# Rescheduling of the first routing part inside the attention loop: step slots on VectorE, the counts matmul, the gate exponential and the scatter start

A Trainium2 kernel in raw Bass, reviewed for correctness before it was run.

## The reference

~~~python
import numpy as np
import jax
import jax.numpy as jnp
def _softmax(x, axis=-1):
    return jax.nn.softmax(x, axis=axis)
def _gelu(x):
    return jax.nn.gelu(x, approximate=True)
def _silu(x):
    return jax.nn.silu(x)
def _sigmoid(x):
    return jax.nn.sigmoid(x)
def _layernorm(x, axis=-1, eps=1e-05):
    m = jnp.mean(x, axis=axis, keepdims=True)
    v = jnp.var(x, axis=axis, keepdims=True)
    return (x - m) / jnp.sqrt(v + eps)
def _scatter_add(tgt, idx, src, axis=0):
    return tgt.at[idx].add(src)
def _segment_sum(src, seg, n):
    return jax.ops.segment_sum(src, seg, n)
kernel_name = 'mk_seq_preln_d1_jaxref_r8_15c86d'
def setup_inputs(seed: int=0):
    np.random.seed(seed)
    _w = jnp.asarray
    def _L0_attn_setup():
        import jax, jax.numpy as jnp
        import numpy as np
        DIM = 128
        DIM_INNER = 192
        BATCH = 4
        SEQ = 512
        def log_g(x):
            return jnp.where(x >= 0, jnp.log(jax.nn.relu(x) + 0.5), -jax.nn.softplus(-x))
        def associative_scan_log(log_coeffs, log_values):
            a_star = jnp.cumsum(log_coeffs, axis=1)
            log_h0_plus_b = jax.lax.cumlogsumexp(log_values - a_star, axis=1)
            return a_star + log_h0_plus_b
        def _reference_tuple_inner(x, W_hg, b_hg, W_out, b_out, h0):
            seq_len = x.shape[1]
            hg = jnp.einsum('bsd,ed->bse', x, W_hg) + b_hg
            hidden, gate = jnp.split(hg, 2, axis=-1)
            log_coeffs = -jax.nn.softplus(gate)
            log_z = -jax.nn.softplus(-gate)
            log_values = log_z + log_g(hidden)
            prev_log_hidden = jnp.broadcast_to(log_g(h0)[None, None, :], (x.shape[0], 1, h0.shape[0]))
            log_values = jnp.concatenate([prev_log_hidden, log_values], axis=1)
            log_coeffs = jnp.pad(log_coeffs, ((0, 0), (1, 0), (0, 0)))
            log_out = associative_scan_log(log_coeffs, log_values)
            out = jnp.exp(log_out[:, -seq_len:])
            next_hidden = out[:, -1:]
            next_log_hidden = log_out[:, -1:]
            y = jnp.einsum('bsd,ed->bse', out, W_out) + b_out
            return (y, next_hidden, next_log_hidden)
        key = jax.random.key(seed)
        ks = jax.random.split(key, 6)
        s_in = 1.0 / np.sqrt(DIM)
        s_out = 1.0 / np.sqrt(DIM_INNER)
        return {'x': jax.random.normal(ks[0], (BATCH, SEQ, DIM), jnp.float32), 'W_hg': jax.random.normal(ks[1], (2 * DIM_INNER, DIM), jnp.float32) * s_in, 'b_hg': jnp.zeros((2 * DIM_INNER,), jnp.float32), 'W_out': jax.random.normal(ks[2], (DIM, DIM_INNER), jnp.float32) * s_out, 'b_out': jnp.zeros((DIM,), jnp.float32), 'h0': jax.random.normal(ks[3], (DIM_INNER,), jnp.float32)}
    _L0_attn_in = _L0_attn_setup()
    def _L0_ffn_setup():
        import jax, jax.numpy as jnp
        import numpy as np
        B, S, D, H, E, F, K = (2, 128, 128, 16, 8, 512, 2)
        EPS = 1e-05
        def _layernorm(x, g, b):
            mu = jnp.mean(x, axis=-1, keepdims=True)
            var = jnp.mean(jnp.square(x - mu), axis=-1, keepdims=True)
            return (x - mu) * jax.lax.rsqrt(var + EPS) * g + b
        key = jax.random.key(seed)
        ks = jax.random.split(key, 12)
        w = lambda k, shape: jax.random.normal(k, shape, dtype=jnp.float32) * 0.02
        return {'x': jax.random.normal(ks[0], (B, S, D), dtype=jnp.float32), 'ln1_g': jnp.ones((D,), jnp.float32), 'ln1_b': jnp.zeros((D,), jnp.float32), 'ln2_g': jnp.ones((D,), jnp.float32), 'ln2_b': jnp.zeros((D,), jnp.float32), 'Wq': w(ks[1], (D, D)), 'Wk': w(ks[2], (D, D)), 'Wv': w(ks[3], (D, D)), 'Wo': w(ks[4], (D, D)), 'Wg': w(ks[5], (D, E)), 'W1': w(ks[6], (E, D, F)), 'b1': jnp.zeros((E, F), jnp.float32), 'W2': w(ks[7], (E, F, D)), 'b2': jnp.zeros((E, D), jnp.float32)}
    _L0_ffn_in = _L0_ffn_setup()
    _d = {'L0_attn_x': _L0_attn_in['x'], 'L0_attn_W_hg': _L0_attn_in['W_hg'], 'L0_attn_b_hg': _L0_attn_in['b_hg'], 'L0_attn_W_out': _L0_attn_in['W_out'], 'L0_attn_b_out': _L0_attn_in['b_out'], 'L0_attn_h0': _L0_attn_in['h0'], 'L0_ffn_ln1_g': _L0_ffn_in['ln1_g'], 'L0_ffn_ln1_b': _L0_ffn_in['ln1_b'], 'L0_ffn_ln2_g': _L0_ffn_in['ln2_g'], 'L0_ffn_ln2_b': _L0_ffn_in['ln2_b'], 'L0_ffn_Wq': _L0_ffn_in['Wq'], 'L0_ffn_Wk': _L0_ffn_in['Wk'], 'L0_ffn_Wv': _L0_ffn_in['Wv'], 'L0_ffn_Wo': _L0_ffn_in['Wo'], 'L0_ffn_Wg': _L0_ffn_in['Wg'], 'L0_ffn_W1': _L0_ffn_in['W1'], 'L0_ffn_b1': _L0_ffn_in['b1'], 'L0_ffn_W2': _L0_ffn_in['W2'], 'L0_ffn_b2': _L0_ffn_in['b2']}
    _x0 = _d['L0_attn_x']
    _d['L0_attn_x'] = jax.random.normal(jax.random.fold_in(jax.random.key(seed), 1), (32, 256, 128), dtype=_x0.dtype)
    del _x0
    return _d
def reference(L0_attn_x, L0_attn_W_hg, L0_attn_b_hg, L0_attn_W_out, L0_attn_b_out, L0_attn_h0, L0_ffn_ln1_g, L0_ffn_ln1_b, L0_ffn_ln2_g, L0_ffn_ln2_b, L0_ffn_Wq, L0_ffn_Wk, L0_ffn_Wv, L0_ffn_Wo, L0_ffn_Wg, L0_ffn_W1, L0_ffn_b1, L0_ffn_W2, L0_ffn_b2):
    def _L0_attn_ref(x, W_hg, b_hg, W_out, b_out, h0):
        import jax, jax.numpy as jnp
        import numpy as np
        DIM = 128
        DIM_INNER = 192
        BATCH = 4
        SEQ = 512
        def log_g(x):
            return jnp.where(x >= 0, jnp.log(jax.nn.relu(x) + 0.5), -jax.nn.softplus(-x))
        def associative_scan_log(log_coeffs, log_values):
            a_star = jnp.cumsum(log_coeffs, axis=1)
            log_h0_plus_b = jax.lax.cumlogsumexp(log_values - a_star, axis=1)
            return a_star + log_h0_plus_b
        def _reference_tuple_inner(x, W_hg, b_hg, W_out, b_out, h0):
            seq_len = x.shape[1]
            hg = jnp.einsum('bsd,ed->bse', x, W_hg) + b_hg
            hidden, gate = jnp.split(hg, 2, axis=-1)
            log_coeffs = -jax.nn.softplus(gate)
            log_z = -jax.nn.softplus(-gate)
            log_values = log_z + log_g(hidden)
            prev_log_hidden = jnp.broadcast_to(log_g(h0)[None, None, :], (x.shape[0], 1, h0.shape[0]))
            log_values = jnp.concatenate([prev_log_hidden, log_values], axis=1)
            log_coeffs = jnp.pad(log_coeffs, ((0, 0), (1, 0), (0, 0)))
            log_out = associative_scan_log(log_coeffs, log_values)
            out = jnp.exp(log_out[:, -seq_len:])
            next_hidden = out[:, -1:]
            next_log_hidden = log_out[:, -1:]
            y = jnp.einsum('bsd,ed->bse', out, W_out) + b_out
            return (y, next_hidden, next_log_hidden)
        return _reference_tuple_inner(x, W_hg, b_hg, W_out, b_out, h0)[0]
    def _L0_ffn_ref(x, ln1_g, ln1_b, ln2_g, ln2_b, Wq, Wk, Wv, Wo, Wg, W1, b1, W2, b2):
        import jax, jax.numpy as jnp
        import numpy as np
        B, S, D, H, E, F, K = (2, 128, 128, 16, 8, 512, 2)
        EPS = 1e-05
        def _layernorm(x, g, b):
            mu = jnp.mean(x, axis=-1, keepdims=True)
            var = jnp.mean(jnp.square(x - mu), axis=-1, keepdims=True)
            return (x - mu) * jax.lax.rsqrt(var + EPS) * g + b
        Bb, Ss, Dd = x.shape
        Dh = Dd // H
        h = _layernorm(x, ln1_g, ln1_b)
        q = (h @ Wq).reshape(Bb, Ss, H, Dh)
        k = (h @ Wk).reshape(Bb, Ss, H, Dh)
        v = (h @ Wv).reshape(Bb, Ss, H, Dh)
        scores = jnp.einsum('bqhd,bkhd->bhqk', q, k) / jnp.sqrt(jnp.float32(Dh))
        attn = jax.nn.softmax(scores, axis=-1)
        ctx = jnp.einsum('bhqk,bkhd->bqhd', attn, v).reshape(Bb, Ss, Dd)
        x = x + ctx @ Wo
        m = _layernorm(x, ln2_g, ln2_b)
        xt = m.reshape(-1, Dd)
        T = xt.shape[0]
        probs = jax.nn.softmax(xt @ Wg, axis=-1)
        wts, idx = jax.lax.top_k(probs, K)
        wts = wts / jnp.sum(wts, axis=-1, keepdims=True)
        h1 = jax.nn.gelu(jnp.einsum('td,edf->etf', xt, W1) + b1[:, None, :])
        ye = jnp.einsum('etf,efd->etd', h1, W2) + b2[:, None, :]
        sel = ye[idx, jnp.arange(T)[:, None], :]
        moe_out = jnp.sum(wts[..., None] * sel, axis=1).reshape(Bb, Ss, Dd)
        return x + moe_out
    x = L0_attn_x
    x = x + _L0_attn_ref(_layernorm(x, axis=-1), L0_attn_W_hg, L0_attn_b_hg, L0_attn_W_out, L0_attn_b_out, L0_attn_h0)
    x = x + _L0_ffn_ref(_layernorm(x, axis=-1), L0_ffn_ln1_g, L0_ffn_ln1_b, L0_ffn_ln2_g, L0_ffn_ln2_b, L0_ffn_Wq, L0_ffn_Wk, L0_ffn_Wv, L0_ffn_Wo, L0_ffn_Wg, L0_ffn_W1, L0_ffn_b1, L0_ffn_W2, L0_ffn_b2)
    return x
_drawn_inputs = setup_inputs
def setup_inputs(seed=0):
    import zlib
    import numpy as np
    out = dict(_drawn_inputs(seed))
    spreads = {'L0_attn_b_hg': (0.0, 0.1),
     'L0_attn_b_out': (0.0, 0.1),
     'L0_ffn_ln1_g': (1.0, 0.6),
     'L0_ffn_ln1_b': (0.0, 0.8),
     'L0_ffn_ln2_g': (1.0, 0.6),
     'L0_ffn_ln2_b': (0.0, 0.8),
     'L0_ffn_b1': (0.0, 0.8),
     'L0_ffn_b2': (0.0, 0.28)}
    factors = {'L0_attn_h0': 3.165,
     'L0_ffn_Wq': 8.0,
     'L0_ffn_Wk': 8.0,
     'L0_ffn_Wv': 3.4,
     'L0_ffn_Wo': 3.972,
     'L0_ffn_W1': 3.478,
     'L0_ffn_W2': 3.185}
    for name, (base, spread) in spreads.items():
        noise = np.random.default_rng([zlib.crc32(name.encode()), seed]).standard_normal(out[name].shape)
        drawn = base * np.exp(spread * noise) if base else spread * noise
        out[name] = jnp.asarray(drawn.astype(out[name].dtype))
    for name, factor in factors.items():
        out[name] = (out[name] * factor).astype(out[name].dtype)
    return out
~~~

## The kernel before

This version passed the check below.

Parts that the change does not touch are left out, as marked.

~~~python
from contextlib import ExitStack
import numpy as np
import concourse.bass as bass
from concourse import mybir
ALU = mybir.AluOpType
ACT = mybir.ActivationFunctionType
AX = mybir.AxisListType
F32 = mybir.dt.float32
F16 = mybir.dt.float16
I32 = mybir.dt.int32
U32 = mybir.dt.uint32
P = 128
D = 128
NB, SL = 32, 256
T = NB * SL
NT = T // P
NG = NT // 4
NO = NT // 8
DI = 192
HC = DI // 2
HK = 64
NCH = DI // HK
H, DH = 16, 8
NE, F = 8, 512
FC = F // P
BS = 256
SEQ0 = [0, 12, 24, NB]
NP = len(SEQ0) - 1
# ... lines 29 to 33 left out
NBLK = BLK0[-1]
HN = TILE0[1]
TAB0 = [0, 2 * SEQ0[1] * SL // BS - (NE - 1)] + BLK0[2:]
NTAB = max(t1 - t0 for t0, t1 in zip(TAB0, TAB0[1:]))
NCLEAR = -(-NBLK * BS // 512)
EPS = 1e-5
MUL = 32.0
BIG = 3.0e38
C_ID = 0
C_TRI = C_ID + P
C_KEY = C_TRI + P
C_END = C_KEY + NE
def constants():
# ... lines 47 to 52 left out
    edge[:, :, 1, :] = MUL
    return c, edge.reshape(4, -1), blocks
def layer_kernel(nc, x, w_hg, b_hg, w_out, b_out, h0, g1, be1, g2, be2, wq, wk, wv, wo, wg, w1, b1,
                 w2, b2, const, const_sel, const_blk, out):
    x_tok = x.rearrange("b (m p) d -> p (b m) d", p=P)
    out_tok = out.rearrange("b (m p) d -> p (b m) d", p=P)
    xs = nc.dram_tensor("expert_in", (NBLK * BS, 2 * D), F16, kind="Internal").ap()
    ys = nc.dram_tensor("expert_out", (NBLK * BS, D), F32, kind="Internal").ap()
    hl_dram = nc.dram_tensor("qk_parts", (NB, P, 4, SL), F16, kind="Internal").ap()
    ctx = ExitStack()
    with ctx:
        def sb(name, shape, dt=F32):
            return ctx.enter_context(nc.sbuf_tensor(name, shape, dt))
        def sem(name):
            return ctx.enter_context(nc.semaphore(name))
        bank = [ctx.enter_context(nc.psum_tensor(f"bank{k}", [P, 512], F32)) for k in range(8)]
# ... lines 69 to 72 left out
        X = sb("X", [P, NT, D])
        HT = sb("HT", [P, T])
        HTS = HT[:, :].bitcast(F16).rearrange("p (c t) -> p c t", c=2)
        MH = HT[:, :].rearrange("p (n d) -> p n d", d=D)
        V32 = MH
        MHL = HT[:, :].bitcast(F16).rearrange("p (n d) -> p n d", d=2 * D)
        Z = sb("Z", [P, NT, D])
# ... lines 80 to 101 left out
        QK = [sb(f"QK{s}", [P, 4, 2, SL], F16) for s in range(4)]
        VA = [sb(f"VA{s}", [P, 16, 64]) for s in range(2)]
        arena = sb("arena", [P, 8640])
        at = [0]
        def view(n, dt=F32):
# ... lines 107 to 109 left out
            assert at[0] <= 8640
            return v if dt == F32 else v.bitcast(dt)
        at[0] = 6976
        whg = view(2 * 2 * DI, F16).rearrange("p (a c) -> p a c", a=2)
# ... lines 114 to 118 left out
        def gate_view(k, s):
            return zflat[:, (3 * k + s) * 512:(3 * k + s + 1) * 512]
        zg, ag, sh, gv = ([gate_view(k, s) for s in range(3)] for k in range(4))
        whg_in = zflat[:, 6144:6144 + 2 * DI]
# ... lines 123 to 131 left out
        PT = [view(512) for _ in range(8)]
        CT = view(512).rearrange("p (a t) -> p a t", a=2)
# ... lines 134 to 136 left out
        CN = view(2 * D).rearrange("p (t d) -> p t d", t=2)
        CNT = view(SL)
# ... lines 139 to 141 left out
        MT = view(512)
        lgs = [view((t1 - t0) * NE) for t0, t1 in zip(TILE0, TILE0[1:])]
        key, oh1, oh2, l2, cum = (view(HN * NE) for _ in range(5))
        by_token = [view(HN) for _ in range(9)]
# ... lines 146 to 159 left out
        XT = [view(2 * BS, F16).rearrange("p (c t) -> p c t", c=2) for _ in range(4)]
        G32 = [view(FC * BS) for _ in range(2)]
        GH, GL = ([QK[s][:, 2 * k:2 * k + 2, :, :].rearrange("p a b t -> p (a b t)") for s in range(4)]
                  for k in range(2))
        YB = [view(2 * D).rearrange("p (h d) -> p h d", h=2) for _ in range(2)]
# ... lines 165 to 237 left out
        wo_done = sem("wo_done")
        x3_ready = sem("x3_ready")
        wst_in = [sem(f"wst_in{k}") for k in range(2)]
        wsplit = sem("wsplit")
# ... lines 242 to 246 left out
        xh5 = sem("xh5")
        norm_last = sem("norm_last")
        rs_last = sem("rs_last")
        lg_read = sem("lg_read")
        cnt_read = sem("cnt_read")
        xh5a = sem("xh5a")
        xh5d = sem("xh5d")
        tp5 = sem("tp5")
        mt_ready = sem("mt_ready")
        mh_ready = sem("mh_ready")
        base_ready = sem("base_ready")
        lg_done = sem("lg_done")
        tot_ready = sem("tot_ready")
        cnt_sum = sem("cnt_sum")
        dif_ready = sem("dif_ready")
        exp6 = sem("exp6")
        idx_ready = sem("idx_ready")
        tab_ready = sem("tab_ready")
        route_done = sem("route_done")
        scattered = [sem(f"scattered{k}") for k in range(NP)]
        xt_in = [sem(f"xt_in{k}") for k in range(4)]
        x7_ready = sem("x7_ready")
        hi5_ready = sem("hi5_ready")
        b1_done = sem("b1_done")
        b1_added = sem("b1_added")
        w1_own = sem("w1_own")
        id_ready = sem("id_ready")
        up_done = sem("up_done")
        gelu_done = sem("gelu_done")
        gl_ready = sem("gl_ready")
        down_done = sem("down_done")
        yb_ready = sem("yb_ready")
        yb_out = [sem(f"yb_out{k}") for k in range(2)]
        gat_in = [sem(f"gat_in{k}") for k in range(1 + NG - GRP0[1])]
        comb = sem("comb")
        o_out = [sem(f"o_out{k}") for k in range(2)]
        den_ready = sem("den_ready")
        gh_own = sem("gh_own")
        gh_act = sem("gh_act")
        cmb_own = sem("cmb_own")
        NPAR = 24
        ROUTE = [q + 4 for q in SEQ0[1:]]
        ROUTE0 = ROUTE[0]
        LAST = NO - 1
        def stats_at(b):
            return (b - 5) // 4 if b >= 5 and (b - 5) % 4 == 0 and (b - 5) // 4 < LAST else None
        def group_at(b):
            j, g = divmod(b, 4)
            return 2 * j + g if b >= 0 and g < 2 and j < LAST else None
        LEAD = 26
        def flat(ap):
            return ap.rearrange("p a d -> p (a d)")
        def tiles(buf, i):
            return buf[:, 4 * i:4 * i + 4, :]
        def octet(buf, j):
            return buf[:, 8 * j:8 * j + 8, :]
        def used(eng, sem_, n):
            if not isinstance(n, int) or n >= 1:
                eng.wait_ge(sem_, n)
        def part_of(tile):
            return sum(tile >= t for t in TILE0[1:-1])
        def blocks(eng, first, body, next_part=None):
            begin = TAB0[1] // 4 - 1 if next_part else 1
            for b in range(first, 4 * begin):
                if next_part and b == TAB0[1] - 7:
                    next_part(1)
                body(b, b % 4)
            end = NBLK // 4 - 2
            cuts = [(TAB0[2] - 7) // 4] if next_part else []
            for p, (r0, r1) in enumerate(zip([begin] + cuts, cuts + [end])):
                if p:
                    next_part(2)
                with eng.Fori(r0, r1) as r:
                    for q in range(4):
                        body(4 * r + q, q)
            for b in range(4 * end, NBLK):
                body(b, b % 4)
        def exists(b):
            return not isinstance(b, int) or 0 <= b < NBLK
        block = ctx.enter_context(nc.Block())
        @block.sync
        def _(sp):
            def load_x(j):
                sp.dma_start(octet(X, j), x_tok[:, 8 * j:8 * j + 8, :]).then_inc(x_in[j], 16)
            def par(dst, src):
# ... lines 332 to 436 left out
        def _(pool):
# ... lines 438 to 442 left out
            def scaled(dst, src, j, n, t):
                return nc.gpsimd.tensor_scalar(dst, src, rr[j % 2][:, n, t:t + 1], nmr[j % 2][:, n, t:t + 1],
                                               ALU.mult, ALU.add)
            def power1(j):
# ... lines 447 to 570 left out
            def moments5(j):
                T_, S_ = nc.gpsimd.tensor_tensor, nc.gpsimd.tensor_scalar
                pool.wait_ge(st5, j + 1)
                if j:
                    pool.wait_ge(xh5, 2 * j)
                small5(T_, ssum[:, :], mom[:, :, 1], mom[:, :, 4], ALU.add)
                small5(T_, sdif[:, :], mom[:, :, 1], mom[:, :, 4], ALU.subtract)
                small5(T_, sm2[:, :], mom[:, :, 2], mom[:, :, 5], ALU.add)
                pool.wait_ge(ln5_own, 7 * j + 3)
                small5(S_, mean[0][:, :], ssum[:, :], 0.5, 0.0, ALU.mult, ALU.add)
                small5(T_, sq[:, :], sdif[:, :], sdif[:, :], ALU.mult)
                pool.wait_ge(ln5_own, 7 * j + 5)
                small5(S_, sq[:, :], sq[:, :], D / 4.0, 0.0, ALU.mult, ALU.add)
                pool.wait_ge(ln5_own, 7 * j + 6)
                small5(T_, sq[:, :], sm2[:, :], sq[:, :], ALU.add)
                pool.wait_ge(ln5_own, 7 * j + 7)
                S_(vv[0][:, 0, :], sq[:, :], 1.0 / D, EPS, ALU.mult, ALU.add).then_inc(norm5, 1)
                pool.wait_ge(norm5, j + 1)
                T_(rr[0][:, 0, :], vv[0][:, 0, :], mhalf[:, 0, :], ALU.pow).then_inc(rs5, 1)
            def normed5(j, g):
                pool.wait_ge(rs5, j + 1)
                if j >= 2:
                    pool.wait_ge(tp5, 2 * j - 2)
                    pool.wait_ge(mh_ready, j - 1)
                for t in range(4 * g, 4 * g + 4):
                    last = nc.gpsimd.tensor_scalar(xh[j % 2][:, t, :], Z[:, 8 * j + t, :], mean[0][:, t:t + 1],
                                                   rr[0][:, 0, t:t + 1], ALU.subtract, ALU.mult)
                last.then_inc(xh5, 1)
            def hi5(j):
                pool.wait_ge(va_ready, 2 * (4 * j + 4))
                pool.wait_ge(xh5, 2 * j + 2)
                nc.gpsimd.tensor_copy(octet(MHL, j)[:, :, 0:D], xh[j % 2][:, :, :]).then_inc(hi5_ready, 1)
            def lo5(j):
                pool.wait_ge(hi5_ready, j + 1)
                nc.gpsimd.tensor_tensor(octet(MHL, j)[:, :, D:2 * D], xh[j % 2][:, :, :], octet(MHL, j)[:, :, 0:D],
                                        ALU.subtract).then_inc(mh_ready, 1)
            def base(j):
                nc.gpsimd.tensor_tensor(octet(X, j), octet(X, j), octet(Z, j), ALU.add).then_inc(base_ready, 1)
            def scatter(n, k):
                pool.indirect_dma_start(xs, bass.IndirectOffsetOnAxis(idx[:, k, n:n + 1], 0),
                                        MHL[:, n, :], None).then_inc(scattered[part_of(n)], 16)
            def scatter_step(i):
                return 16 * (ROUTE0 + 4) + i * 12 // 5
            sent = [0]
            def scatter_due(before):
                i = sent[0]
                if i < 2 * HN and scatter_step(i) < before:
                    if i == 0:
                        pool.wait_ge(mh_ready, OCT0[1])
                        pool.wait_ge(idx_ready, 1)
                    pool.wait_ge(st_done, min(scatter_step(i), 16 * NB - 1) + 1)
                    scatter(i // 2, i % 2)
                    sent[0] += 1
                    return True
                return False
            for b in range(2, NB + 1):
                if b < NB:
                    expand(b)
                if b - 2 < 2 * NE:
                    split_weight(b - 2)
                j, phase = divmod(b - 6, 4)
                due = 16 * b + 5
                if 0 <= j < LAST and phase == 0:
                    moments5(j)
                    scatter_due(due)
                    normed5(j, 0)
                    scatter_due(due)
                    normed5(j, 1)
                if 0 <= j < LAST and phase == 1:
                    hi5(j)
                    scatter_due(due)
                    lo5(j)
                if 0 <= j < LAST and phase == 2:
                    base(j)
                while scatter_due(due):
                    pass
            while scatter_due(32 * NB):
                pass
            for n in range(HN, NT):
                if n == HN + 8:
                    pool.wait_ge(norm_last, 1)
                    nc.gpsimd.tensor_tensor(rr[1][:, 0, :], vv[1][:, 0, :], mhalf[:, 0, :], ALU.pow)\
                        .then_inc(rs_last, 1)
                if n == HN + 12:
                    lo5(LAST)
# ... lines 656 to 661 left out
            pool.wait_ge(base_ready, NO)
            for p in range(NP):
                pool.wait_ge(scattered[p], 32 * (TILE0[p + 1] - TILE0[p]))
            for part in range(NP):
                for s in range(2):
                    pool.wait_ge(yb_out[s], 16 * ((BLK0[part + 1] + 1 - s) // 2))
# ... lines 668 to 674 left out
        def _(act):
            def copy(dst, src):
                return nc.scalar.activation(dst, src, ACT.Copy)
            def normed1(j):
                act.wait_ge(nmr1, j + 1)
# ... lines 680 to 705 left out
            def gates(u):
                s, c, k = u % 3, u % NCH, u % 2
                H_, G_ = bank[2 * k][:, :], bank[2 * k + 1][:, :]
# ... lines 709 to 747 left out
                if i >= 1:
                    parts3(i - 1)
            def exp_step(t):
                act.wait_ge(st_done, t + 1)
                if t >= 8:
                    act.wait_ge(pv_done, t // 4 - 1)
                nc.scalar.activation(PT[t % 8], bank[3 + t % 2][:, :], ACT.Exp, scale=DH ** -0.5)\
                    .then_inc(exp_done, 1)
            def max_evac(n):
                act.wait_ge(nmt_done, n + 1)
                if n >= 2:
                    act.wait_ge(nmt_in[(n - 2) % 4], 16 * ((n - 2) // 4 + 1))
                nc.scalar.activation(nmt[n % 2], bank[7][0:H, 0:SL], ACT.Copy, scale=1.0 / MUL)\
                    .then_inc(nmt_ready, 1)
            def ctx_evac(b):
                act.wait_ge(pv_done, 4 * b + 4)
                if b:
                    act.wait_ge(ctt_done, b)
                copy(CT, bank[5][:, :].rearrange("p (a t) -> p a t", a=2)).then_inc(ct_ready, 1)
            def cnt_evac(b):
                act.wait_ge(cnt_done, b + 1)
                nc.scalar.activation(CNT, bank[6][:, 0:SL], ACT.Identity, bias=bqkv[:, 2:3]).then_inc(cnt_ready, 1)
            def mt_evac(k):
                act.wait_ge(tp5, k + 1)
                if k:
                    act.wait_ge(lg_done, k)
                nc.scalar.activation(MT, bank[6][:, :], ACT.Identity, bias=aff[:, 3:4], scale=aff[:, 2:3])\
                    .then_inc(mt_ready, 1)
            def exp_gate(part):
                act.wait_ge(dif_ready, part + 1)
                n = TILE0[part + 1] - TILE0[part]
                nc.scalar.activation(w_2[:, 0:n], dif[:, 0:n], ACT.Exp).then_inc(exp6, 1)
            for s in range(2):
                act.wait_ge(hl_out[s], 16 * NG // 2)
            max_evac(0)
            for b in range(NB + 1):
                for c in range(16):
                    if b < NB:
                        exp_step(16 * b + c)
                    if c == 0 and group_at(b - 7) is not None:
                        mt_evac(group_at(b - 7))
                    for part in range(NP - 1):
                        if c == 2 and b == ROUTE[part] + 2:
                            exp_gate(part)
                    if b > 0 and c == 3:
                        ctx_evac(b - 1)
                    if b + 1 < NB and c == 9:
                        max_evac(b + 1)
                    if b > 0 and c == 10:
                        cnt_evac(b - 1)
            act.wait_ge(nmr5, 1)
            act.wait_ge(tp5, 2 * LAST - 2)
            act.wait_ge(mh_ready, LAST - 1)
            for t in range(4):
                last = nc.scalar.activation(xh[LAST % 2][:, t, :], Z[:, 8 * LAST + t, :], ACT.Identity,
                                            bias=nmr[1][:, 0, t:t + 1], scale=rr[1][:, 0, t:t + 1])
            last.then_inc(xh5a, 1)
            for g in range(2):
                act.wait_ge(tp5, 2 * LAST + g + 1)
                nc.scalar.activation(MT_last[g], bank[g][:, :], ACT.Identity, bias=aff[:, 3:4], scale=aff[:, 2:3])\
                    .then_inc(mt_ready, 1)
            act.wait_ge(xh5a, 1)
            act.wait_ge(xh5d, 1)
            copy(octet(MHL, LAST)[:, :, 0:D], xh[LAST % 2][:, :, :]).then_inc(hi5_ready, 1)
            exp_gate(NP - 1)
            act.wait_ge(tab_ready, 1)
            def gelu(b, q):
                s = q % 2
                e = act.value_load(blke[0:1, bass.ds(b, 1)], min_val=0, max_val=NE - 1)
                act.wait_ge(up_done, b + 1)
                used(act, gl_ready, b - 1)
                for c in range(FC):
                    last = nc.scalar.activation(G32[s][:, BS * c:BS * c + BS],
                                                bank[2 + 2 * s + c // 2][:, BS * (c % 2):BS * (c % 2) + BS],
                                                ACT.Gelu_apprx_tanh, bias=b1s[:, bass.ds(e * FC + c, 1)])
                last.then_inc(gelu_done, 1)
                used(act, down_done, b - 3)
                act.wait_ge(gelu_done, b + 1)
                copy(GH[q][:, 0:2 * BS], G32[s][:, 0:2 * BS]).then_inc(gh_act, 1)
            def experts(b, q):
                if exists(b + 2):
                    gelu(b + 2, (q + 2) % 4)
            blocks(act, -2, experts, next_part=lambda p: act.wait_ge(tab_ready, p + 1))
        @block.vector
        def _(dve):
            V = nc.vector
# ... lines 834 to 988 left out
            def ctx_add(b):
                dve.wait_ge(wo_done, b + 1)
                z2 = Z[:, 2 * b:2 * b + 2, :]
                V.tensor_tensor(z2, bank[7][:, 0:2 * D].rearrange("p (n d) -> p n d", d=D), z2, ALU.add)\
                    .then_inc(x3_ready, 1)
            def stat5(j, t):
                if t == 0:
                    dve.wait_ge(x3_ready, 4 * j + 4)
                    if j:
                        dve.wait_ge(norm5, j)
# ... lines 999 to 1010 left out
            def by_tile(v):
                return v.rearrange("p (n e) -> p n e", e=NE)
            def by_expert(v):
                return v.rearrange("p (e n) -> p e n", e=NE)
            def route(part):
                nt, nb = TILE0[part + 1] - TILE0[part], TAB0[part + 1] - TAB0[part]
# ... lines 1017 to 1021 left out
                of_blocks = slice(TAB0[part], TAB0[part + 1])
                sums = bank[4][:, 0:2 * NE] if part == NP - 1 else bank[7][:, 320:320 + 2 * NE]
                def over_e(v):
                    return v[:, :, None].broadcast_to([P, nt, NE])
                keys = cst[:, None, C_KEY:C_KEY + NE].broadcast_to([P, nt, NE])
                if part < NP - 1:
                    dve.wait_ge(lg_read, GRP0[part + 1])
                dve.wait_ge(ones_ready, 1)
# ... lines 1030 to 1054 left out
                dve.wait_ge(cnt_sum, part + 1)
                V.tensor_copy(cnts, sums).then_inc(cnt_read, 1)
                dve.wait_ge(cnt_read, part + 1)
                yield
                number, before = cnts[:, 0:NE], cnts[:, NE:2 * NE]
# ... lines 1060 to 1081 left out
                yield
                start = (0.0, endb[:, 2 * NE - 1:2 * NE], float(BLK0[NP - 1]))[part]
                step(V.tensor_tensor_scan(ends, ones[:, 0:ns], nblk[:, 0:ns], start, ALU.mult, ALU.add))
                yield
# ... lines 1086 to 1095 left out
                yield
                if part < NP - 1:
                    if part == 0:
                        step(V.tensor_scalar(rows, ends, float(BS), None, ALU.mult))
# ... lines 1100 to 1126 left out
                yield
                ends = (endb[0:1, 0:NE], endb[0:1, :], endl[0:1, :])[part]
                ne = 3 * NE if part == 1 else NE
                past = blkc[:, 0:nb * ne].rearrange("p (b e) -> p b e", e=ne)
                step(V.tensor_tensor(past, blkn[:, of_blocks, None].broadcast_to([1, nb, ne]),
                                     ends[:, None, :].broadcast_to([1, nb, ne]), ALU.is_ge))
                yield
                step(V.tensor_reduce(blkf[:, 0:nb], past, AX.X, ALU.add))
                yield
                if part == 1:
                    step(V.tensor_copy(blki[:, 0:nb], blkf[:, 0:nb]))
                    yield
                    V.tensor_scalar(blke[:, of_blocks], blki[:, 0:nb], NE - 1, None, ALU.bitwise_and)\
                        .then_inc(tab_ready, 1)
                else:
                    V.tensor_scalar(blke[:, of_blocks], blkf[:, 0:nb], float(NE - 1), None, ALU.min)\
                        .then_inc(tab_ready, 1)
                yield
                dve.wait_ge(exp6, part + 1)
                step(V.tensor_scalar(w_1, w_2, 1.0, None, ALU.add))
                yield
                step(V.reciprocal(wts[:, 0, of_tiles], w_1))
                yield
                V.tensor_tensor(wts[:, 1, of_tiles], w_2, wts[:, 0, of_tiles], ALU.mult).then_inc(route_done, 1)
                for done in (idx_ready, tab_ready, route_done):
                    dve.wait_ge(done, part + 1)
                yield
            routes = [route(part) for part in range(NP - 1)]
            for u in range(LEAD):
                max_chunk(u)
            for b in range(NB + 1):
                for c in range(16):
                    if 16 * b + c + LEAD < 16 * NB:
                        max_chunk(16 * b + c + LEAD)
                    if stats_at(b) is not None and c < 8:
                        stat5(stats_at(b), c)
                    if c == 5 and 2 <= b < 2 + NE:
                        if group_at(b - 7) is not None:
                            dve.wait_ge(lg_done, group_at(b - 7) + 1)
                        b1_add(b - 2)
                    if c == 6 and group_at(b - 7) is not None:
                        read_logits(group_at(b - 7))
                    for r0, rest in zip(ROUTE, routes):
                        if 16 * r0 + 6 <= 16 * b + c < 16 * r0 + 22 or 16 * r0 + 37 <= 16 * b + c < 16 * r0 + 78:
                            next(rest, None)
                            if 16 * b + c + LEAD >= 16 * NB:
                                next(rest, None)
                    if b > 0 and c == 6:
                        ctx_norm(b - 1)
                    if b > 0 and c == 13:
                        ctx_add(b - 1)
            for rest in routes:
                for _ in rest:
                    pass
            s = LAST % 2
            dve.wait_ge(x3_ready, NB)
            dve.wait_ge(norm5, LAST)
            stats(LAST, Z)
            moments(LAST, norm_last)
            dve.wait_ge(rs_last, 1)
            V.scalar_tensor_tensor(nmr[s][:, 0, :], mean[s][:, :], -1.0, rr[s][:, 0, :], ALU.mult, ALU.mult)\
                .then_inc(nmr5, 1)
            dve.wait_ge(tp5, 2 * LAST - 2)
            dve.wait_ge(mh_ready, LAST - 1)
            for t in range(4, 8):
                last = V.tensor_scalar(xh[s][:, t, :], Z[:, 8 * LAST + t, :], mean[s][:, t:t + 1],
                                       rr[s][:, 0, t:t + 1], ALU.subtract, ALU.mult)
            last.then_inc(xh5d, 1)
            dve.wait_ge(lg_done, 2 * NO)
            step(V.tensor_copy(lgs[NP - 1][:, -8 * NE:], bank[2][:, 0:8 * NE]))
            dve.wait_ge(lg_read, 2 * LAST)
            for _ in route(NP - 1):
                pass
            def split(b, q):
                dve.wait_ge(gelu_done, b + 1)
                used(dve, down_done, b - 3)
                V.tensor_copy(GH[q][:, 2 * BS:], G32[q % 2][:, 2 * BS:]).then_inc(gh_own, 1)
                dve.wait_ge(gh_act, b + 1)
                dve.wait_ge(gh_own, b + 1)
                V.tensor_tensor(GL[q], G32[q % 2], GH[q], ALU.subtract).then_inc(gl_ready, 1)
            def y_out(b, s):
                e = dve.value_load(blke[0:1, bass.ds(b, 1)], min_val=0, max_val=NE - 1)
                dve.wait_ge(down_done, b + 1)
                used(dve, yb_out[s], 8 * (b - s))
                parts = bank[6 + s][:, :].rearrange("p (h k d) -> p h k d", h=2, k=2)
# ... lines 1212 to 1243 left out
        def _(pe):
            def mm(dst, lhsT, rhs, start=True, stop=True):
                return nc.tensor.matmul(dst, lhsT, rhs, start=start, stop=stop)
            def transposes(bk, src, t0):
                for t in range(4):
                    last = nc.tensor.transpose(bk[:, P * t:P * t + P], src[:, t0 + t, :], ident)
                return last
            pe.wait_ge(const_in, 16)
            for j in range(NO):
# ... lines 1253 to 1335 left out
            def st_half(t, kt):
                n, g, j = t // 16, t // 4 % 4, t % 4
                k = QK[n % 4][32 * j:32 * j + 32, g, :, :]
                return mm(bank[3 + t % 2][:, SL * kt:SL * kt + SL], k[:, 1, P * kt:P * kt + P], k[:, 0, :])
            def s_half(u, qt):
                n, g, j = u // 16, u // 4 % 4, u % 4
                k = QK[n % 4][32 * j:32 * j + 31, g, :, :]
                return mm(bank[u % 3][:, SL * qt:SL * qt + SL], k[:, 0, P * qt:P * qt + P], k[:, 1, :])
            def st_waits(t):
                if t % 16 == 0:
# ... lines 1346 to 1385 left out
            def max_t(n):
                pe.wait_ge(max_done, 16 * n + 16)
                if n > 0:
                    pe.wait_ge(nmt_ready, n)
                    pe.wait_ge(x3_ready, max(n - 2, 0))
                for qt in range(2):
                    last = mm(bank[7][0:H, P * qt:P * qt + P], nmax[n % 2][:, qt, :], ident)
                last.then_inc(nmt_done, 1)
            def b1_shift(k, half):
                if half == 0:
                    pe.wait_ge(wst_in[k % 2], 16 * (k // 2 + 1))
                    pe.wait_ge(x3_ready, k + 1)
                for c in range(FC // 2 * half, FC // 2 * half + FC // 2):
                    last = mm(bank[7][:, 256 + FC * k + c:256 + FC * k + c + 1], wst[k % 2][:, P * c:P * c + P],
# ... lines 1400 to 1412 left out
                pe.wait_ge(cn_ready, b + 1)
                for qt in range(2):
                    last = nc.tensor.transpose(bank[6][:, P * qt:P * qt + P], CN[:, qt, :], ident)
                last.then_inc(cnt_done, 1)
            def ctx_o(b, more):
                pe.wait_ge(cnt_ready, b + 1)
                if more:
                    pe.wait_ge(nmt_ready, b + 3)
                for qt in range(2):
                    last = mm(bank[7][:, P * qt:P * qt + P], CNT[:, P * qt:P * qt + P], wos[:, :])
                last.then_inc(wo_done, 1)
            def tp5_group(k):
                j, g = divmod(k, 2)
                pe.wait_ge(xh5, k + 1)
                transposes(bank[6], xh[j % 2], 4 * g).then_inc(tp5, 1)
            def logits(k, dst, mt, tiles=range(4)):
                if tiles[0] == 0:
                    pe.wait_ge(mt_ready, k + 1)
                for t in tiles:
                    last = mm(dst[:, NE * t:NE * t + NE], mt[:, P * t:P * t + P], wgs[:, :])
                if tiles[-1] == 3:
                    last.then_inc(lg_done, 1)
            def counts(part, dst):
                pe.wait_ge(tot_ready, part + 1)
                mm(dst[:, 0:NE], ones[:, 0:P], tot)
                mm(dst[:, NE:2 * NE], cst[:, C_TRI:C_TRI + P], tot).then_inc(cnt_sum, 1)
            pe.wait_ge(lo_ready, NG - 1)
            pe.wait_ge(v3_ready, NG - 1)
            for u in range(LEAD):
                scores(0, u, False, True)
                if u == 17:
                    max_t(0)
            pe.wait_ge(lo_ready, NG)
            pe.wait_ge(v3_ready, NG)
            for t in range(16 * NB + 16):
                b, c = t // 16, t % 16
                if b < NB:
                    scores(t, t + LEAD, True, t + LEAD < 16 * NB)
                if c % 4 == 2 and 6 <= t < 16 * NB + 6:
                    pv((t - 6) // 4)
                if c < 2 and 2 <= b < 2 + NE:
                    b1_shift(b - 2, c)
                if c in (3, 4) and group_at(b - 7) is not None:
                    pe.wait_ge(x3_ready, b - 1)
                    pe.wait_ge(lg_read, group_at(b - 7))
                    logits(group_at(b - 7), bank[7][:, 288:288 + 4 * NE], MT, range(2 * c - 6, 2 * c - 4))
                for part in range(NP - 1):
                    if c == 3 and b == ROUTE[part] + 2:
                        pe.wait_ge(x3_ready, b - 1)
                        counts(part, bank[7][:, 320:320 + 2 * NE])
                if b > 0 and c == 5:
                    if group_at(b - 7) is not None:
                        pe.wait_ge(mt_ready, group_at(b - 7) + 1)
                    ctx_t(b - 1)
                if b + 1 < NB and c == 8:
                    if 2 <= b < 2 + NE:
                        pe.wait_ge(b1_added, b - 1)
                    if group_at(b - 7) is not None:
                        pe.wait_ge(lg_read, group_at(b - 7) + 1)
                    if b - 2 in ROUTE:
                        pe.wait_ge(cnt_read, ROUTE.index(b - 2) + 1)
                    max_t(b + 1)
                if b > 0 and c == 9:
                    ctx_n(b - 1)
                if b > 0 and c == 12:
                    ctx_o(b - 1, b + 1 < NB)
                if c == 13 and group_at(b - 6) is not None:
                    tp5_group(group_at(b - 6))
            pe.wait_ge(x3_ready, NB)
            pe.wait_ge(xh5a, 1)
            transposes(bank[0], xh[LAST % 2], 0).then_inc(tp5, 1)
            pe.wait_ge(xh5d, 1)
            transposes(bank[1], xh[LAST % 2], 4).then_inc(tp5, 1)
            for g in range(2):
                logits(2 * LAST + g, bank[2][:, 4 * NE * g:4 * NE * g + 4 * NE], MT_last[g])
            counts(NP - 1, bank[4][:, 0:2 * NE])
            pe.wait_ge(tab_ready, 1)
            pe.wait_ge(cnt_read, NP)
            pe.wait_ge(wsplit, 4 * NE)
            def expert_of(b):
                return pe.value_load(blke[0:1, bass.ds(b, 1)], min_val=0, max_val=NE - 1)
            def up_part(w, e, c):
                return w[:, bass.ds(e, 1), P * c:P * c + P].rearrange("p a f -> p (a f)")
            def up(b, q, e):
                for c in range(FC):
                    dst = bank[2 + 2 * (q % 2) + c // 2][:, BS * (c % 2):BS * (c % 2) + BS]
                    mm(dst, up_part(w1h, e, c), XT[q][:, 0, :], stop=False)
                    yield
                    mm(dst, up_part(w1h, e, c), XT[q][:, 1, :], start=False, stop=False)
                    yield
                    last = mm(dst, up_part(w1l, e, c), XT[q][:, 0, :], start=False)
                    if c < FC - 1:
                        yield
                last.then_inc(up_done, 1)
                yield
            def down(b, q, e):
                for h in range(2):
                    dst = bank[6 + q % 2][:, 2 * P * h:2 * P * h + 2 * P]
                    for c in range(FC):
                        x = slice(BS * c + P * h, BS * c + P * h + P)
                        w = w2p[:, bass.ds(e, 1), c, :, :].rearrange("p a k d -> p (a k d)")
                        mm(dst, GH[q][:, x], w, start=c == 0, stop=False)
                        yield
                        w = w2p[:, bass.ds(e, 1), c, 0, :].rearrange("p a d -> p (a d)")
                        last = mm(dst[:, 0:P], GL[q][:, x], w, start=False, stop=c == FC - 1)
                        if h == 0 or c < FC - 1:
                            yield
                last.then_inc(down_done, 1)
                yield
            known = {}
            def experts(b):
# ... lines 1524 to 1536 left out
                for turn in range(12):
                    for _ in zip(range(1), ups):
                        pass
                    for _ in zip(range(1 + turn % 2), downs):
                        pass
                    if turn == 4 and exists(b + 4):
                        if b + 4 in TAB0:
                            pe.wait_ge(tab_ready, TAB0.index(b + 4) + 1)
                        known[b + 4] = expert_of(b + 4)
            for b in range(-3, NBLK):
                experts(b)
def kernel(**inputs):
# ... lines 1549 to 1578 left out
    args = [nc.dram_tensor(k, v.shape, mybir.dt.from_np(v.dtype), kind="ExternalInput").ap()
            for k, v in arrays.items()]
    args.append(nc.dram_tensor("out", (NB, SL, D), F32, kind="ExternalOutput").ap())
    layer_kernel(nc, *args)
    return run_bass_kernel_spmd(nc, [arrays], core_ids=[0]).results[0]["out"]
~~~

## The change

The routing of the first token part was packed into a few sequences right after its logits were ready, which crowded VectorE. The change spreads its steps over chosen chunk slots: sixteen before the counts matmul, which moves to sequence 20 (`COUNT[0]`), and the rest at four to six per sequence afterwards. The counts matmul goes ahead of the logits of that sequence, so both results in bank 7 are read together at chunk 6. The scatters of the first part start later, at sequence 25 (`SEND0`), and are issued one every two chunks.

~~~diff
--- before.py
+++ after.py
@@ -285,9 +285,10 @@
         gh_act = sem("gh_act")
         cmb_own = sem("cmb_own")
         NPAR = 24
         ROUTE = [q + 4 for q in SEQ0[1:]]
-        ROUTE0 = ROUTE[0]
+        COUNT = [ROUTE[0] + 4, ROUTE[1] + 2]
+        SEND0 = ROUTE[0] + 9
         LAST = NO - 1
         def stats_at(b):
             return (b - 5) // 4 if b >= 5 and (b - 5) % 4 == 0 and (b - 5) // 4 < LAST else None
         def group_at(b):
@@ -609,9 +610,9 @@
             def scatter(n, k):
                 pool.indirect_dma_start(xs, bass.IndirectOffsetOnAxis(idx[:, k, n:n + 1], 0),
                                         MHL[:, n, :], None).then_inc(scattered[part_of(n)], 16)
             def scatter_step(i):
-                return 16 * (ROUTE0 + 4) + i * 12 // 5
+                return 16 * SEND0 + 2 * i
             sent = [0]
             def scatter_due(before):
                 i = sent[0]
                 if i < 2 * HN and scatter_step(i) < before:
@@ -786,9 +787,9 @@
                         exp_step(16 * b + c)
                     if c == 0 and group_at(b - 7) is not None:
                         mt_evac(group_at(b - 7))
                     for part in range(NP - 1):
-                        if c == 2 and b == ROUTE[part] + 2:
+                        if c == 2 and b == COUNT[part]:
                             exp_gate(part)
                     if b > 0 and c == 3:
                         ctx_evac(b - 1)
                     if b + 1 < NB and c == 9:
@@ -1165,9 +1166,13 @@
                             dve.wait_ge(lg_done, group_at(b - 7) + 1)
                         b1_add(b - 2)
                     if c == 6 and group_at(b - 7) is not None:
                         read_logits(group_at(b - 7))
-                    for r0, rest in zip(ROUTE, routes):
+                    if 16 * ROUTE[0] + 7 <= 16 * b + c < 16 * COUNT[0] + 4 and c in (1, 3, 10, 12):
+                        next(routes[0])
+                    if b == COUNT[0] and c in (6, 9, 11, 15) or b > COUNT[0] and c in (1, 3, 7, 9, 11, 15):
+                        next(routes[0], None)
+                    for r0, rest in zip(ROUTE[1:], routes[1:]):
                         if 16 * r0 + 6 <= 16 * b + c < 16 * r0 + 22 or 16 * r0 + 37 <= 16 * b + c < 16 * r0 + 78:
                             next(rest, None)
                             if 16 * b + c + LEAD >= 16 * NB:
                                 next(rest, None)
@@ -1451,16 +1456,16 @@
                 if c % 4 == 2 and 6 <= t < 16 * NB + 6:
                     pv((t - 6) // 4)
                 if c < 2 and 2 <= b < 2 + NE:
                     b1_shift(b - 2, c)
+                for part in range(NP - 1):
+                    if c == 3 and b == COUNT[part]:
+                        pe.wait_ge(x3_ready, b - 1)
+                        counts(part, bank[7][:, 320:320 + 2 * NE])
                 if c in (3, 4) and group_at(b - 7) is not None:
                     pe.wait_ge(x3_ready, b - 1)
                     pe.wait_ge(lg_read, group_at(b - 7))
                     logits(group_at(b - 7), bank[7][:, 288:288 + 4 * NE], MT, range(2 * c - 6, 2 * c - 4))
-                for part in range(NP - 1):
-                    if c == 3 and b == ROUTE[part] + 2:
-                        pe.wait_ge(x3_ready, b - 1)
-                        counts(part, bank[7][:, 320:320 + 2 * NE])
                 if b > 0 and c == 5:
                     if group_at(b - 7) is not None:
                         pe.wait_ge(mt_ready, group_at(b - 7) + 1)
                     ctx_t(b - 1)
@@ -1468,10 +1473,10 @@
                     if 2 <= b < 2 + NE:
                         pe.wait_ge(b1_added, b - 1)
                     if group_at(b - 7) is not None:
                         pe.wait_ge(lg_read, group_at(b - 7) + 1)
-                    if b - 2 in ROUTE:
-                        pe.wait_ge(cnt_read, ROUTE.index(b - 2) + 1)
+                    if b in COUNT:
+                        pe.wait_ge(cnt_read, COUNT.index(b) + 1)
                     max_t(b + 1)
                 if b > 0 and c == 9:
                     ctx_n(b - 1)
                 if b > 0 and c == 12:
~~~

## The check

The check is the build for the chip, then a run in the instruction-level simulator with its race detector on. The run must end, and the outputs must be finite and agree with the reference within bounds. The ways it can end:

A. it passes
B. a data race: two accesses to the same memory (SBUF, PSUM or DRAM) that nothing orders, a PSUM bank conflict among them
C. a semaphore race: a wait that different increments can meet, or an increment or clear that is not ordered with a wait and can change what the wait sees
D. deadlock or hang: instructions wait on each other for ever, whether the build finds the cycle, the simulator stops, or the run times out
E. NaN or inf turns up in an output or on the way
F. wrong values: finite, but they differ from the reference by more than the check allows
G. a read of memory that was never written or still holds another tile's data, or an access out of bounds
H. the build refuses the kernel: no space, an operand or instruction that the hardware rules do not allow, or a check of the builder such as low-precision accumulation
I. the chip stops the program with an error

## The review, before the run

With `SEQ0 = [0, 12, 24, 32]`, `ROUTE` is [16, 28, 36], `COUNT` is [20, 30] and `SEND0` is 25. Part 1 keeps its old places (counts at b=30, window from 16*28+6). Only part 0 moves.

**Bank 7 at b=20 (most exposed).** `group_at(13)` is 7, so counts and logits now share b=20; at the old b=18 there was no group.
- PE issues counts into columns 320:336 at c=3, then logits 7 into 288:320 at c=3 and c=4. A VectorE read of the counts while logits are being written would be a bank conflict.
- VectorE's first part-0 slot after c=3 is c=6. It stands after `read_logits(7)`, whose group is complete only at `lg_done` 8. A counts copy there follows every logits matmul.
- PE's next write to bank 7 is `max_t(21)` at c=8, behind `lg_read` 8 and the new `cnt_read` 1 (`if b in COUNT`).
- Counts now precede the `lg_read` 7 wait, but PE already passed that wait before `max_t(20)` at b=19. `x3_ready` 19 covers `ctx_add(18)`. `ctx_o(18)` waited for `nmt_ready` 21, so ScalarE's read is over too.
- All these matmuls have start and stop set, so cleared written-bits lose no partial sum.

**Step count of the generator (least trust).**
- Slots before counts: b=16 gives c=10, 12; b=17 to 19 give four each; b=20 gives c=1, 3. That is 16, the same as the old window [+6, +22).
- In the old version a copy inside the first 16 calls would have hung: VectorE at t=277 would wait for counts at t=291, while PE runs only about three score chunks ahead of the maxima. `tot_ready` also had to come within those 16.
- So the copy is call 17 or slightly later. The new code needs exactly 17. PE blocks at (20,8) for `cnt_read`, and VectorE's next slot (20,9) first needs `max_chunk(355)`, whose scores PE issues at t=329.
- The hidden lines 1030–1054 decide this. Equal counts in both versions and the unguarded `next(routes[0])` suggest 16 is exact.

**Waits at b=20.** If `dif_ready` or `tot_ready` came as late as call 16, VectorE at (20,3) needs only scores (323, 349). PE issues these before counts, and they need the exponential of chunk 321; ScalarE has done 322 before `exp_gate(0)`. There is no cycle.

**Route 0 finished before route 1.** They share `key`, `oh1`, `dif`, `w_2` and `tot`. The old second window had 41 calls, so at most 41 are needed. The new slots give 4 + 7*6 + 2 = 48 before route 1 starts at (28,6); call 41 falls at (27,1). `exp_gate(1)` rewrites `w_2` only after `dif_ready` 2, later in VectorE order than route 0's last reads. Route 0's wait on `exp6` protects `dif`.

**Pool and `idx_ready`.**
- Pool blocks at b=25 before `expand(26)`. `VA` and `va_ready` point to `expand` feeding `pv`, first needed at t=422.
- At least six calls follow the index step, so it is at most second-phase call 35, at (26,1) = t 417. That is tight but acyclic.
- `st_done` waits in pass b stay at or below 16b+5, as before. The last scatter step is 400+94 = 494, reached in pass 31. All 48 scatters are issued, so `scattered[0]` reaches 768.

**Scatters overlapping route 1.** They read `idx` columns of tiles 0–23 and `MHL` octets 0–2. Route 1 should write other tiles, and `hi5`/`lo5` write octets 5 and 6. The old tail already overlapped part-1 scatters with route 2 in the same way.

**Closed.** `zip(ROUTE[1:], routes[1:])` pairs 28 with route 1. `COUNT.index(30)+1` is 2, as before. At b=30 `group_at(23)` is None, so the new PE order changes nothing there. `stat5` at b=21 and 25 waits for `norm5` from Pool passes 18 and 22, both before the block at 25. Shapes, dtypes and arithmetic are untouched. `ROUTE0` has no visible use left; a use in an omitted line would stop the build.

Chances: A 81%, B 5%, C 1%, D 7%, E 0.5%, F 2%, G 1%, H 2%, I 0.5%.

Forecast: A

## The result

The version passed the check. It also gave the right result on a Trainium2 chip.

## An earlier try

An earlier version of this change deadlocked:

~~~text
DeadlockException: Deadlock detected!
simulate(): machine quiescent with 15 timeline(s) still parked — deadlock:
  core 0 I-1270: parked on SemWait { wait: SyncWait { sync_type: semaphore, id: 177, ant_name: Some("pv_done"), wait_mode: sem_ge_imm, wait_value: Some(68), wait_reg: None }, receive_overhead_ns: 35 }
  core 0 I-1271: parked on DeviceAcquire { device: Engine { engine: Pool, component: WAIT_STAGE }, role: OTHER, parts: DeviceParts { mask: 65535, mode: 0 } }
  core 0 I-1273: parked on DeviceAcquire { device: Engine { engine: Pool, component: WAIT_STAGE }, role: OTHER, parts: DeviceParts { mask: 65535, mode: 0 } }
  core 0 I-12853: parked on DeviceAcquire { device: Engine { engine: PE, component: WAIT_STAGE }, role: OTHER, parts: DeviceParts { mask: 65535, mode: 0 } }
  core 0 I-12853: parked on SemWait { wait: SyncWait { sync_type: semaphore, id: 168, ant_name: Some("max_done"), wait_mode: sem_ge_imm, wait_value: Some(285), wait_reg: None }, receive_overhead_ns: 29 }
  core 0 I-12854: parked on DeviceAcquire { device: Engine { engine: PE, component: WAIT_STAGE }, role: OTHER, parts: DeviceParts { mask: 65535, mode: 0 } }
[cut]
~~~

From that version to this one:

~~~diff
--- before.py
+++ after.py
@@ -1161,19 +1161,19 @@
                         max_chunk(16 * b + c + LEAD)
                     if stats_at(b) is not None and c < 8:
                         stat5(stats_at(b), c)
                     if c == 5 and 2 <= b < 2 + NE:
                         if group_at(b - 7) is not None:
                             dve.wait_ge(lg_done, group_at(b - 7) + 1)
                         b1_add(b - 2)
                     if c == 6 and group_at(b - 7) is not None:
                         read_logits(group_at(b - 7))
-                    if ROUTE[0] <= b < COUNT[0] and c in (1, 3, 10, 12):
+                    if 16 * ROUTE[0] + 7 <= 16 * b + c < 16 * COUNT[0] + 4 and c in (1, 3, 10, 12):
                         next(routes[0])
                     if b == COUNT[0] and c in (6, 9, 11, 15) or b > COUNT[0] and c in (1, 3, 7, 9, 11, 15):
                         next(routes[0], None)
                     for r0, rest in zip(ROUTE[1:], routes[1:]):
                         if 16 * r0 + 6 <= 16 * b + c < 16 * r0 + 22 or 16 * r0 + 37 <= 16 * b + c < 16 * r0 + 78:
                             next(rest, None)
                             if 16 * b + c + LEAD >= 16 * NB:
                                 next(rest, None)
                     if b > 0 and c == 6:
~~~

## Which parts matter

Each of these was run through the same check:

- the change without its part at lines 1455 to 1455 (from `if c in (3, 4) and group_at(b - 7) is not None:`) of the kernel before: deadlocked ("DeadlockException: Deadlock detected! / simulate(): machine quiescent with 8 timeline(s) still parked — deadlock: /   core 0 I-1322: parked on SemWait { wait: SyncWait { sync_type: semaphore, id: 177, ant_name: Some("pv_done"), wait_mode: sem_ge_imm, wait_value: Some(84), wait_reg: None }, receive_overhead_ns: 35 }")
- the change without its part at lines 1459 to 1473 (from `for part in range(NP - 1):`) of the kernel before: deadlocked ("DeadlockException: Deadlock detected! / simulate(): machine quiescent with 18 timeline(s) still parked — deadlock: /   core 0 I-1313: parked on SemWait { wait: SyncWait { sync_type: semaphore, id: 177, ant_name: Some("pv_done"), wait_mode: sem_ge_imm, wait_value: Some(76), wait_reg: None }, receive_overhead_ns: 35 }")

## Why

Part 0 of the routing is a generator. Each `next(routes[0])` runs some VectorE steps, and they may wait on PE or on earlier VectorE work. Both engines run in order, so every wait must find its producer reachable.

**First call against `read_logits(5)`.** `route` starts with `dve.wait_ge(lg_read, GRP0[part + 1])`. For part 0 that is 6, since `HN` is 24 tiles, or six groups (`GRP0` itself is in omitted lines). Group 5 is read at (b=16, c=6), by VectorE itself.
- The passing code opens the slots at `16 * ROUTE[0] + 7`, so the first call is at (16,10), behind `read_logits(5)` in the same stream.
- The earlier try tested `ROUTE[0] <= b < COUNT[0]`, so its first call was at (16,1). That call stands before (16,6) in VectorE's code and waits for an increment which only (16,6) can give.
- The tool text fits. `max_chunk(283)` precedes the call at (16,1) and brings `max_done` to 284. PE is parked on `max_done` 285, which chunk 284 at (16,2) would supply.
- Both versions have 16 calls before the counts are used, so the fault was the place of the first call and not the number.

**Sixteen calls, then the copy.** The slots are two at b=16, four each at b=17 to 19, and (20,1) and (20,3).
- PE issues `counts` at (20,3), then waits at (20,8) for `cnt_read` 1.
- VectorE's call 17 is at (20,6). The following slot, (20,9), first needs chunk 355, whose scores PE issues at t=329, after (20,8).
- The copy that raises `cnt_read` must therefore be done by call 17, and the pass shows that it is.
- Dropping the slot at (20,3) would move it to (20,9) and close a cycle (not run).

**Counts and wait must move together.**
- Without the inserted counts block, no counts matmul is left before the end of the loop. VectorE at (20,6) waits for `cnt_sum` 1 and PE at (20,8) for `cnt_read` 1; that run deadlocked.
- Without the part that removes the old block and changes the wait, PE runs `counts(0)` at (18,3), which needs `tot_ready` 1, and then waits for `cnt_read` 1 at (18,8). VectorE raises `cnt_read` only at (20,6), and to get there it needs scores that PE issues later. That run deadlocked too. Which of the two PE waits stopped it is not shown.
- The parked `pv_done` values 68, 76 and 84 equal 4·(b+1) for b = 16, 18 and 20. That matches PE stopping in those sequences if Pool's `expand(b + 2)` reuses a `VA` slot.

**Bank 7 at b=20.** Counts (320:336) and logits 7 (288:320) share the bank. VectorE reads at c=6, with `read_logits(7)` first, and the last logits matmul at c=4 raises `lg_done`. PE writes the bank again only behind `lg_read` 8 and `cnt_read` 1. A slot at c=4 could read while PE writes the second half of the logits, which the Trainium skill, "PSUM — Partial Sum Buffer", calls a collision (not run).

**`idx_ready`.** Pool waits for it in pass 25, before `expand(26)`. If `expand` feeds `pv`, PE stops at t=422 without it, so VectorE must raise it by (26,3). The pass shows that it does; the margin is not shown.

**Not settled.** No run isolates the order of counts and logits: the two runs above remove the counts or duplicate them. `lg_done` comes at c=4 in either order, so the order may not matter for correctness.

## On a chip

The chip result reported with the check was right, so the schedule also held under that run's real timing. A bank-7 overlap would be the danger on a chip; the Trainium skill, "PSUM — Partial Sum Buffer", says the hardware raises an error there and does not arbitrate. Here the semaphores in the code exclude such an overlap, as far as the shown lines go.

## The review in hindsight

The forecast was right. The deciding step was the slot count: "That is 16, the same as the old window", together with the observation that PE blocks at (20,8) while (20,9) needs chunk 355. This fixes the copy at call 17, and the pass agrees.

The review had one real gap. It listed "b=16 gives c=10, 12" without asking why the window opens at +7. The first call waits for `lg_read` 6, which `read_logits(5)` raises at (16,6) on the same engine. That line was visible, and it is exactly where the earlier try deadlocked. Its argument from "Equal counts in both versions and the unguarded `next(routes[0])`" was right about the number of calls, but it says nothing of where the first call stands: the earlier try had both as well.

A second step was right but left a reason out. "The old second window had 41 calls, so at most 41 are needed" does not mention the drain after the loop, `for rest in routes:` with `for _ in rest:`, which could finish leftover steps. The old version's pass still gives the bound: the last step of the route reads `w_2`, which `exp_gate(1)` rewrites inside the loop, so a step of route 0 left for the drain would have used part 1's values. For `idx_ready` there is a bound as well, because Pool waited for it inside the loop.

Reading `expand` as feeding `pv` fits the `pv_done` values in the tool text.

## What to carry to other kernels

When steps of a generator are moved to new slots of an in-order engine, check the first call's waits against the place where that same engine raises them; a slot a few chunks too early waits on its own future. Then count the calls up to each step that another engine waits for, and check that the slot it falls in is still reachable while that engine is blocked. Move a matmul and the wait that pairs with it together: one run here lost the matmul and one kept the old wait and old matmul, and both deadlocked.
